# A change to a kernel

A Trainium2 kernel in raw Bass. Each change is traced through the code before it is run; then its result is given, and at the end why.

## The inputs

From the reference program:

~~~python
kernel_name = 'mk_xattn_seq_d1_seqx_r4_71cd49'
_drawn_inputs = setup_inputs
def setup_inputs(seed: int=0):
    np.random.seed(seed)
    _w = jnp.asarray
    def _rec_inputs():
        import jax
        import jax.numpy as jnp
        _rk = jax.random.key(seed)
        x = -0.000125 + 0.9999 * jax.random.normal(jax.random.fold_in(_rk, 1), (16, 112, 512), jnp.float32)
        _lenS = 112 - jax.random.randint(jax.random.fold_in(_rk, 7), (16,), 0, max(1, 112 // 4) + 1, jnp.int32)
        _lenS2 = 375 - jax.random.randint(jax.random.fold_in(_rk, 8), (16,), 0, max(1, 375 // 4) + 1, jnp.int32)
        _ctx_1024P = jax.random.normal(jax.random.fold_in(_rk, 11), (16, 16, 256), jnp.float32)
        _ctx_1024c = jax.random.dirichlet(jax.random.fold_in(_rk, 511), 0.3 * jnp.ones((16,), jnp.float32), (16, 375))
        _ctx_1024t = jnp.einsum('bsk,bkd->bsd', _ctx_1024c, _ctx_1024P)
        _ctx_1024t = _ctx_1024t * jax.lax.rsqrt(jnp.mean(jnp.square(_ctx_1024t)) + 1e-12) * 0.953939
        ctx_1024 = 4.13588e-05 + 0.999923 * (_ctx_1024t + 0.3 * jax.random.normal(jax.random.fold_in(_rk, 611), (16, 375, 256), jnp.float32))
        return (x, ctx_1024)
    x, ctx_1024 = _rec_inputs()
    def _L0_xattn_setup():
        import jax, jax.numpy as jnp
        import numpy as np
        EPS = 1e-06
        def _rmsnorm(x, w):
            var = jnp.mean(jnp.square(x), axis=-1, keepdims=True)
            return x * jax.lax.rsqrt(var + EPS) * w
        key = jax.random.key(seed)
        ks = jax.random.split(key, 6)
        B, N, M = (4, 1024, 512)
        d_model, memory_dim = (512, 256)
        hidden_states = jax.random.normal(ks[0], (B, N, d_model), dtype=jnp.float32)
        memory = jax.random.normal(ks[1], (B, M, memory_dim), dtype=jnp.float32)
        W_mem = jax.random.normal(ks[2], (d_model, memory_dim), dtype=jnp.float32) / np.sqrt(memory_dim)
        W_gate = jax.random.normal(ks[3], (d_model, 2 * d_model), dtype=jnp.float32) / np.sqrt(2 * d_model)
        b_gate = jax.random.normal(ks[4], (d_model,), dtype=jnp.float32) * 0.01
        norm_w = jnp.ones((d_model,), dtype=jnp.float32)
        return {'hidden_states': hidden_states, 'memory': memory, 'W_mem': W_mem, 'W_gate': W_gate, 'b_gate': b_gate, 'norm_w': norm_w}
    _L0_xattn_all = _L0_xattn_setup()
    _L0_xattn_in = {k: v for k, v in _L0_xattn_all.items() if k in ('W_mem', 'W_gate', 'b_gate', 'norm_w')}
    del _L0_xattn_all
    return {'x': x, 'ctx_1024': ctx_1024, 'L0_xattn_W_mem': _L0_xattn_in['W_mem'], 'L0_xattn_W_gate': _L0_xattn_in['W_gate'], 'L0_xattn_b_gate': _L0_xattn_in['b_gate'], 'L0_xattn_norm_w': _L0_xattn_in['norm_w']}
def setup_inputs(seed=0):
    import zlib
    import numpy as np
    out = dict(_drawn_inputs(seed))
    spreads = {'L0_xattn_norm_w': (1.0, 0.2)}
    factors = {'L0_xattn_b_gate': 50.776}
    for name, (base, spread) in spreads.items():
        noise = np.random.default_rng([zlib.crc32(name.encode()), seed]).standard_normal(out[name].shape)
        drawn = base * np.exp(spread * noise) if base else spread * noise
        out[name] = jnp.asarray(drawn.astype(out[name].dtype))
    for name, factor in factors.items():
        out[name] = (out[name] * factor).astype(out[name].dtype)
    return out
~~~

## The kernel

This version passes the check below.

~~~python
from contextlib import ExitStack
import concourse.bass as bass
from concourse import mybir
ALU = mybir.AluOpType
ACT = mybir.ActivationFunctionType
AX = mybir.AxisListType
F32 = mybir.dt.float32
F32R = mybir.dt.float32r
P = 128
B, N, M, D, E = 16, 112, 375, 512, 256
GROUP = 4
G = B // GROUP
NG = GROUP * N
KD, KE = D // P, E // P
MT = -(-M // P)
MROWS = [min(P, M - P * t) for t in range(MT)]
SCORE_SCALE = float(D) ** -0.5
EPS = 1e-6
def build(nc: bass.Bass, xT, memT, memN, w_mem, w_memT, w_gateT, vecs, outT):
    with ExitStack() as ctx:
        def sb(name, shape, dt=F32):
            return ctx.enter_context(nc.sbuf_tensor(name, shape, dt))
        def bank(name):
            return ctx.enter_context(nc.psum_tensor(name, [P, 512], F32))
        def sem(name):
            return ctx.enter_context(nc.semaphore(name))
        x = sb("x", [P, G, KD, NG])
        x_hi = sb("x_hi", [P, G, KD, NG], F32R)
        x_lo = sb("x_lo", [P, G, KD, NG], F32R)
        wq = sb("wq", [P, KD, E])
        wq_hi = sb("wq_hi", [P, KD, E], F32R)
        wq_lo = sb("wq_lo", [P, KD, E], F32R)
        wc = sb("wc", [P, KE, D])
        wc_hi = sb("wc_hi", [P, KE, D], F32R)
        wc_lo = sb("wc_lo", [P, KE, D], F32R)
        wg = sb("wg", [P, 2 * KD, D])
        wg_hi = sb("wg_hi", [P, KD, D], F32R)
        wg_lo = sb("wg_lo", [P, KD, D], F32R)
        ww_hi = sb("ww_hi", [P, KE, D], F32R)
        ww_lo = sb("ww_lo", [P, KE, D], F32R)
        bw = sb("bw", [P, 2 * KD])
        half_b = sb("half_b", [P, KD])
        ident = sb("ident", [N, N])
        mean_of = sb("mean_of", [P, P])
        mem_t = sb("mem_t", [P, GROUP, KE * M])
        mem_n = sb("mem_n", [P, GROUP, MT * E])
        qT = sb("qT", [P, KE, NG])
        neg_max = sb("neg_max", [P, 2])
        row_sum = sb("row_sum", [P, 2])
        row_inv = sb("row_inv", [P, 2])
        probs = sb("probs", [P, 2, M])
        probsT = sb("probsT", [P, 2, MT * N])
        aT_hi = sb("aT_hi", [P, 2, KE, NG], F32R)
        aT_lo = sb("aT_lo", [P, 2, KE, NG], F32R)
        gated = sb("gated", [P, 2, NG])
        squares = sb("squares", [P, 2, NG])
        sq_sum = sb("sq_sum", [P, NG])
        rstd = sb("rstd", [P, NG])
        eps = sb("eps", [P, 1])
        p_scores = bank("p_scores")
        p_probsT = bank("p_probsT")
        p_aT = bank("p_aT")
        p_q = bank("p_q")
        p_logit = [bank("p_logit0"), bank("p_logit1")]
        p_ctx = [bank("p_ctx0"), bank("p_ctx1")]
        ld_x = [sem(f"ld_x{g}") for g in range(G)]
        ld_wq, ld_wc, ld_wg1, ld_wg2, ld_bw = (sem(n) for n in ("ld_wq", "ld_wc", "ld_wg1", "ld_wg2", "ld_bw"))
        ld_memT = [sem(f"ld_memT{j}") for j in range(GROUP)]
        ld_memN = [sem(f"ld_memN{j}") for j in range(GROUP)]
        stored = sem("stored")
        zeroed, consts, bias_halved = sem("zeroed"), sem("consts"), sem("bias_halved")
        x0_hi, x0_lo, xs_hi, xs_lo = sem("x0_hi"), sem("x0_lo"), sem("xs_hi"), sem("xs_lo")
        wq_hi_ok, wq_lo_ok = sem("wq_hi_ok"), sem("wq_lo_ok")
        wc_hi_ok, wc_lo_ok = sem("wc_hi_ok"), sem("wc_lo_ok")
        wg_hi_ok, wg_lo_ok = sem("wg_hi_ok"), sem("wg_lo_ok")
        ww_made, ww_hi_ok, ww_lo_ok = sem("ww_made"), sem("ww_hi_ok"), sem("ww_lo_ok")
        q_made, q_ready = sem("q_made"), sem("q_ready")
        scores_made, max_made, exp_made, inv_made, probs_ready = (
            sem(n) for n in ("scores_made", "max_made", "exp_made", "inv_made", "probs_ready"))
        probsT_made, probsT_ready = sem("probsT_made"), sem("probsT_ready")
        aT_made, aT_hi_ready, aT_lo_ready = sem("aT_made"), sem("aT_hi_ready"), sem("aT_lo_ready")
        logit_made, ctx_made, tanh_made, gated_made, fused_made, sq_made = (
            sem(n) for n in ("logit_made", "ctx_made", "tanh_made", "gated_made", "fused_made", "sq_made"))
        sq_added = sem("sq_added")
        sq_sum_made, mean_made, rms_made, rstd_made, out_made = (
            sem(n) for n in ("sq_sum_made", "mean_made", "rms_made", "rstd_made", "out_made"))
        def f32(ap):
            return ap.bitcast(F32)
        block = ctx.enter_context(nc.Block())
        @block.sync
        def _(sp):
            def load_memory(b, j):
                sp.dma_start(mem_t[:, j, :], memT[b]).then_inc(ld_memT[j], 16)
                sp.dma_start(mem_n[:, j, :], memN[b]).then_inc(ld_memN[j], 16)
            sp.dma_start(wq[:, :, :], w_mem).then_inc(ld_wq, 16)
            sp.dma_start(x[:, 0], xT[0]).then_inc(ld_x[0], 16)
            load_memory(0, 0)
            sp.dma_start(wg[:, KD:], w_gateT[:, KD:]).then_inc(ld_wg2, 16)
            load_memory(1, 1)
            sp.dma_start(x[:, 1], xT[1]).then_inc(ld_x[1], 16)
            load_memory(2, 2)
            sp.dma_start(wg[:, 0:KD], w_gateT[:, 0:KD]).then_inc(ld_wg1, 16)
            load_memory(3, 3)
            sp.dma_start(wc[:, :, :], w_memT).then_inc(ld_wc, 16)
            sp.dma_start(bw[:, :], vecs).then_inc(ld_bw, 16)
            for g in range(2, G):
                sp.dma_start(x[:, g], xT[g]).then_inc(ld_x[g], 16)
            with sp.Fori(1, G) as g:
                for j in range(GROUP):
                    sp.wait_ge(aT_made, GROUP * g + (j - GROUP + 1))
                    load_memory(GROUP * g + j, j)
            with sp.Fori(0, G) as g:
                for c in range(KD):
                    sp.wait_ge(out_made, KD * g + c + 1)
                    sp.dma_start(outT[g, :, c], x[:, g, c]).then_inc(stored, 16)
            sp.wait_ge(stored, 16 * G * KD)
        @block.tensor
        def _(pe):
            def three(out, w_hi, w_lo, m_hi, m_lo, first, last):
                pe.matmul(out, w_hi, m_hi, start=first, stop=False)
                pe.matmul(out, w_lo, m_hi, start=False, stop=False)
                return pe.matmul(out, w_hi, m_lo, start=False, stop=last)
            def project_q(g):
                for e in range(KE):
                    if e:
                        pe.wait_ge(q_ready, KE * g + e)
                    for k in range(KD):
                        if e == 0:
                            split_x(g, k)
                        mm = three(p_q[:, 0:NG], wq_hi[:, k, e * P:(e + 1) * P], wq_lo[:, k, e * P:(e + 1) * P],
                                   x_hi[:, g, k], x_lo[:, g, k], k == 0, k == KD - 1)
                    mm.then_inc(q_made, 1)
            def split_x(g, k):
                if isinstance(g, int) and g == 0:
                    pe.wait_ge(x0_hi, k + 1)
                    pe.wait_ge(x0_lo, k + 1)
                elif k == 0:
                    pe.wait_ge(xs_lo, g)
            def score(b, j):
                pe.wait_ge(ld_memT[j], 16 * (b // GROUP + 1) if isinstance(b, int) else b * 4 + (16 - 4 * j))
                for e in range(KE):
                    mm = pe.matmul(p_scores[0:N, 0:M], qT[:, e, j * N:(j + 1) * N],
                                   mem_t[:, j, e * M:(e + 1) * M], start=(e == 0), stop=(e == KE - 1))
                mm.then_inc(scores_made, 1)
            def transpose_probs(b, j):
                pe.wait_ge(probs_ready, b + 1)
                for t in range(MT):
                    mm = pe.transpose(p_probsT[0:MROWS[t], t * N:(t + 1) * N],
                                      probs[0:N, j % 2, t * P:t * P + MROWS[t]], ident[:, :])
                mm.then_inc(probsT_made, 1)
            def attend(b, j):
                pe.wait_ge(probsT_ready, b + 1)
                pe.wait_ge(ld_memN[j], 16 * (b // GROUP + 1) if isinstance(b, int) else b * 4 + (16 - 4 * j))
                for e in range(KE):
                    for t in range(MT):
                        mm = pe.matmul(p_aT[:, e * N:(e + 1) * N],
                                       mem_n[0:MROWS[t], j, t * E + e * P:t * E + (e + 1) * P],
                                       probsT[0:MROWS[t], j % 2, t * N:(t + 1) * N],
                                       start=(t == 0), stop=(t == MT - 1))
                mm.then_inc(aT_made, 1)
            def logits_from_x(g, c, ks=range(KD)):
                for k in ks:
                    mm = three(p_logit[c % 2][:, 0:NG], wg_hi[:, k, c * P:(c + 1) * P],
                               wg_lo[:, k, c * P:(c + 1) * P], x_hi[:, g, k], x_lo[:, g, k], k == 0, False)
                return mm
            def logits_from_a(g, c, par):
                for e in range(KE):
                    mm = three(p_logit[c % 2][:, 0:NG], ww_hi[:, e, c * P:(c + 1) * P],
                               ww_lo[:, e, c * P:(c + 1) * P], aT_hi[:, par, e], aT_lo[:, par, e],
                               False, e == KE - 1)
                mm.then_inc(logit_made, 1)
            def context(g, c, par):
                for e in range(KE):
                    mm = three(p_ctx[c % 2][:, 0:NG], wc_hi[:, e, c * P:(c + 1) * P],
                               wc_lo[:, e, c * P:(c + 1) * P], aT_hi[:, par, e], aT_lo[:, par, e],
                               e == 0, e == KE - 1)
                mm.then_inc(ctx_made, 1)
            def mean_square(g):
                pe.wait_ge(sq_sum_made, g + 1)
                pe.matmul(p_logit[1][:, 0:NG], mean_of[:, :], sq_sum[:, :], start=True, stop=True).then_inc(mean_made, 1)
            pe.wait_ge(wq_hi_ok, 1)
            pe.wait_ge(wq_lo_ok, 1)
            project_q(0)
            for j in range(GROUP):
                if j == 0:
                    pe.wait_ge(q_ready, KE)
                else:
                    pe.wait_ge(exp_made, j)
                score(j, j)
                if j == 0:
                    pe.wait_ge(ld_wg2, 16)
                    for e in range(KE):
                        for k in range(KD):
                            mm = pe.matmul(p_ctx[e][:, 0:D], wq[:, k, e * P:(e + 1) * P], wg[:, KD + k],
                                           start=(k == 0), stop=(k == KD - 1))
                        mm.then_inc(ww_made, 1)
                    pe.wait_ge(consts, 2)
                transpose_probs(j, j)
                if j == GROUP - 1:
                    pe.wait_ge(wg_lo_ok, KD)
                    logits_from_x(0, 0)
                if j:
                    pe.wait_ge(aT_lo_ready, j)
                attend(j, j)
            pe.wait_ge(wc_lo_ok, KE)
            pe.wait_ge(ww_lo_ok, KE)
            with pe.Fori(1, G) as g:
                par = (g + 1) % 2
                for j in range(GROUP):
                    b = GROUP * g + j
                    if j == 0:
                        project_q(g)
                        pe.wait_ge(aT_lo_ready, GROUP * g)
                        logits_from_a(g - 1, j, par)
                        pe.wait_ge(q_ready, KE * g + KE)
                        score(b, j)
                        context(g - 1, j, par)
                        logits_from_x(g - 1, 1, range(0, KD // 2))
                        transpose_probs(b, j)
                        logits_from_x(g - 1, 1, range(KD // 2, KD))
                    else:
                        pe.wait_ge(exp_made, b)
                        score(b, j)
                        logits_from_a(g - 1, j, par)
                        if j >= 2:
                            pe.wait_ge(gated_made, KD * g + (j - 1 - KD))
                        context(g - 1, j, par)
                        transpose_probs(b, j)
                        pe.wait_ge(tanh_made, KD * g + (j - KD))
                        if j < GROUP - 1:
                            logits_from_x(g - 1, j + 1)
                        else:
                            logits_from_x(g, 0)
                    pe.wait_ge(aT_lo_ready, b)
                    attend(b, j)
                mean_square(g - 1)
            pe.wait_ge(aT_lo_ready, B)
            par = (G - 1) % 2
            for c in range(KD):
                logits_from_a(G - 1, c, par)
                if c >= 2:
                    pe.wait_ge(gated_made, KD * (G - 1) + c - 1)
                context(G - 1, c, par)
                if c < KD - 1:
                    if c == 0:
                        pe.wait_ge(rms_made, G - 1)
                    else:
                        pe.wait_ge(tanh_made, KD * (G - 1) + c)
                    logits_from_x(G - 1, c + 1)
            mean_square(G - 1)
        @block.scalar
        def _(act):
            def exponentials(b, j):
                act.wait_ge(max_made, b + 1)
                nc.scalar.activation(probs[0:N, j % 2], p_scores[0:N, 0:M], ACT.Exp, bias=neg_max[0:N, j % 2:j % 2 + 1],
                                     accum_out=row_sum[0:N, j % 2:j % 2 + 1]).then_inc(exp_made, 1)
            def read_q(g):
                for e in range(KE):
                    act.wait_ge(q_made, KE * g + e + 1)
                    nc.scalar.activation(qT[:, e], p_q[:, 0:NG], ACT.Copy, scale=SCORE_SCALE).then_inc(q_ready, 1)
            def high_a(b, j, par):
                act.wait_ge(aT_made, b + 1)
                nc.scalar.activation(aT_hi[:, par, :, j * N:(j + 1) * N],
                                     p_aT[:, 0:KE * N].rearrange("p (e n) -> p e n", e=KE),
                                     ACT.Copy).then_inc(aT_hi_ready, 1)
            def tanh(g, c):
                act.wait_ge(logit_made, KD * g + c + 1)
                nc.scalar.activation(gated[:, c % 2], p_logit[c % 2][:, 0:NG], ACT.Tanh, bias=half_b[:, c:c + 1],
                                     scale=0.5).then_inc(tanh_made, 1)
            def square(g, c):
                act.wait_ge(fused_made, KD * g + c + 1)
                nc.scalar.activation(squares[:, c % 2], x[:, g, c], ACT.Square).then_inc(sq_made, 1)
            def root(g):
                act.wait_ge(mean_made, g + 1)
                nc.scalar.activation(rstd[:, :], p_logit[1][:, 0:NG], ACT.Sqrt, bias=eps[:, 0:1]).then_inc(rms_made, 1)
            act.wait_ge(ld_wq, 16)
            nc.scalar.activation(wq_hi[:, :, :], wq[:, :, :], ACT.Copy).then_inc(wq_hi_ok, 1)
            act.wait_ge(ld_x[0], 16)
            for k in range(KD):
                nc.scalar.activation(x_hi[:, 0, k], x[:, 0, k], ACT.Copy).then_inc(x0_hi, 1)
            read_q(0)
            exponentials(0, 0)
            for e in range(KE):
                act.wait_ge(ww_made, e + 1)
                nc.scalar.activation(ww_hi[:, e], p_ctx[e][:, 0:D], ACT.Copy).then_inc(ww_hi_ok, 1)
            high_a(0, 0, 0)
            for j in range(1, GROUP):
                exponentials(j, j)
                if j == 1:
                    act.wait_ge(ld_wg1, 16)
                    for k in range(KD):
                        nc.scalar.activation(wg_hi[:, k], wg[:, k], ACT.Copy).then_inc(wg_hi_ok, 1)
                if j == 2:
                    act.wait_ge(ld_wc, 16)
                    for e in range(KE):
                        nc.scalar.activation(wc_hi[:, e], wc[:, e], ACT.Copy, scale=0.5).then_inc(wc_hi_ok, 1)
                high_a(j, j, 0)
            act.wait_ge(bias_halved, 2)
            with act.Fori(1, G) as g:
                for j in range(GROUP):
                    b = GROUP * g + j
                    if j == 0:
                        read_q(g)
                        tanh(g - 1, j)
                        exponentials(b, j)
                    else:
                        exponentials(b, j)
                        tanh(g - 1, j)
                    high_a(b, j, g % 2)
                    square(g - 1, j)
                root(g - 1)
            for c in range(KD):
                tanh(G - 1, c)
                square(G - 1, c)
            root(G - 1)
        @block.vector
        def _(dve):
            def low(out, whole, high, ready, done):
                if ready is not None:
                    dve.wait_ge(*ready)
                nc.vector.tensor_tensor(out, whole, f32(high), ALU.subtract).then_inc(done, 1)
            def neg_row_max(b, j):
                dve.wait_ge(scores_made, b + 1)
                nc.vector.tensor_reduce(neg_max[0:N, j % 2:j % 2 + 1], p_scores[0:N, 0:M], AX.X, ALU.max,
                                        negate=True).then_inc(max_made, 1)
            def normalise(b, j):
                dve.wait_ge(exp_made, b + 1)
                nc.vector.reciprocal(row_inv[0:N, j % 2:j % 2 + 1], row_sum[0:N, j % 2:j % 2 + 1]).then_inc(inv_made, 1)
                dve.wait_ge(inv_made, b + 1)
                nc.vector.tensor_scalar(probs[0:N, j % 2], probs[0:N, j % 2], row_inv[0:N, j % 2:j % 2 + 1], None,
                                        ALU.mult).then_inc(probs_ready, 1)
            def read_probsT(b, j):
                dve.wait_ge(probsT_made, b + 1)
                full = (MT - 1) * N
                nc.vector.tensor_copy(probsT[:, j % 2, 0:full], p_probsT[:, 0:full])
                nc.vector.tensor_copy(probsT[0:MROWS[-1], j % 2, full:], p_probsT[0:MROWS[-1], full:MT * N])\
                    .then_inc(probsT_ready, 1)
            def low_a(b, j, par):
                dve.wait_ge(aT_hi_ready, b + 1)
                low(aT_lo[:, par, :, j * N:(j + 1) * N], p_aT[:, 0:KE * N].rearrange("p (e n) -> p e n", e=KE),
                    aT_hi[:, par, :, j * N:(j + 1) * N], None, aT_lo_ready)
            def gate_context(g, c):
                dve.wait_ge(tanh_made, KD * g + c + 1)
                dve.wait_ge(ctx_made, KD * g + c + 1)
                nc.vector.scalar_tensor_tensor(out=gated[:, c % 2], in0=gated[:, c % 2], scalar=1.0,
                                               in1=p_ctx[c % 2][:, 0:NG], op0=ALU.add, op1=ALU.mult)\
                    .then_inc(gated_made, 1)
            def outputs(g):
                dve.wait_ge(rms_made, g + 1)
                nc.vector.reciprocal(rstd[:, :], rstd[:, :]).then_inc(rstd_made, 1)
                dve.wait_ge(rstd_made, g + 1)
                for c in range(KD):
                    nc.vector.scalar_tensor_tensor(out=x[:, g, c], in0=x[:, g, c], scalar=bw[:, KD + c:KD + c + 1],
                                                   in1=rstd[:, :], op0=ALU.mult, op1=ALU.mult).then_inc(out_made, 1)
            dve.wait_ge(wq_hi_ok, 1)
            low(wq_lo[:, :, :], wq[:, :, :], wq_hi[:, :, :], None, wq_lo_ok)
            for k in range(KD):
                low(x_lo[:, 0, k], x[:, 0, k], x_hi[:, 0, k], (x0_hi, k + 1), x0_lo)
            neg_row_max(0, 0)
            normalise(0, 0)
            read_probsT(0, 0)
            for e in range(KE):
                low(ww_lo[:, e], p_ctx[e][:, 0:D], ww_hi[:, e], (ww_hi_ok, e + 1), ww_lo_ok)
            low_a(0, 0, 0)
            for j in range(1, GROUP):
                neg_row_max(j, j)
                normalise(j, j)
                if j == 2:
                    for k in range(KD):
                        low(wg_lo[:, k], wg[:, k], wg_hi[:, k], (wg_hi_ok, k + 1), wg_lo_ok)
                read_probsT(j, j)
                low_a(j, j, 0)
            for e in range(KE):
                dve.wait_ge(wc_hi_ok, e + 1)
                nc.vector.scalar_tensor_tensor(out=wc_lo[:, e], in0=wc[:, e], scalar=0.5, in1=f32(wc_hi[:, e]),
                                               op0=ALU.mult, op1=ALU.subtract).then_inc(wc_lo_ok, 1)
            dve.wait_ge(ld_bw, 16)
            nc.vector.tensor_scalar(half_b[:, :], bw[:, 0:KD], 0.5, None, ALU.mult).then_inc(bias_halved, 1)
            nc.vector.memset(eps[:, :], EPS).then_inc(bias_halved, 1)
            with dve.Fori(1, G) as g:
                for j in range(GROUP):
                    b = GROUP * g + j
                    neg_row_max(b, j)
                    normalise(b, j)
                    gate_context(g - 1, j)
                    read_probsT(b, j)
                    low_a(b, j, g % 2)
                outputs(g - 1)
            for c in range(KD):
                gate_context(G - 1, c)
            outputs(G - 1)
        @block.gpsimd
        def _(pool):
            nc.gpsimd.memset(ident[:, :], 0.0).then_inc(zeroed, 1)
            pool.wait_ge(zeroed, 1)
            nc.gpsimd.affine_select(out=ident[:, :], in_=ident[:, :], compare_op=ALU.not_equal, fill=1.0, base=0,
                                    pattern=[[-1, N]], channel_multiplier=1).then_inc(consts, 1)
            nc.gpsimd.memset(mean_of[:, :], 1.0 / D).then_inc(consts, 1)
            for g in range(1, G):
                pool.wait_ge(ld_x[g], 16)
                nc.gpsimd.tensor_copy(x_hi[:, g], x[:, g]).then_inc(xs_hi, 1)
                pool.wait_ge(xs_hi, g)
                nc.gpsimd.tensor_tensor(x_lo[:, g], x[:, g], f32(x_hi[:, g]), ALU.subtract).then_inc(xs_lo, 1)
            def fuse(g, c):
                pool.wait_ge(gated_made, KD * g + c + 1)
                nc.gpsimd.tensor_tensor(x[:, g, c], x[:, g, c], gated[:, c % 2], ALU.add).then_inc(fused_made, 1)
                pool.wait_ge(sq_made, KD * g + c + 1)
                if c == 1:
                    nc.gpsimd.tensor_tensor(sq_sum[:, :], squares[:, 0], squares[:, 1], ALU.add).then_inc(sq_added, 1)
                if c > 1:
                    pool.wait_ge(sq_added, (KD - 2) * g + c - 1)
                    nc.gpsimd.tensor_tensor(sq_sum[:, :], sq_sum[:, :], squares[:, c % 2], ALU.add)\
                        .then_inc(sq_added if c < KD - 1 else sq_sum_made, 1)
            pool.wait_ge(x0_lo, KD)
            with pool.Fori(0, G) as g:
                for c in range(KD):
                    fuse(g, c)
_INS = ["x", "ctx_1024", "L0_xattn_W_mem", "L0_xattn_W_gate", "L0_xattn_b_gate", "L0_xattn_norm_w"]
def kernel(**inputs):
    import numpy as np
    import concourse.bacc as bacc
    from concourse.bass_utils import run_bass_kernel_spmd as run
    x, mem, w_mem, w_gate, b_gate, norm_w = (np.asarray(inputs[n]) for n in _INS)
    def lay(a):
        return np.ascontiguousarray(a)
    padded = np.zeros((B, MT * P, E), mem.dtype)
    padded[:, :M] = mem
    arrays = {
        "xT": lay(x.reshape(G, NG, KD, P).transpose(0, 3, 2, 1)),
        "memT": lay(mem.reshape(B, M, KE, P).transpose(0, 3, 2, 1)).reshape(B, P, KE * M),
        "memN": lay(padded.reshape(B, MT, P, E).transpose(0, 2, 1, 3)).reshape(B, P, MT * E),
        "w_mem": lay(w_mem.reshape(KD, P, E).transpose(1, 0, 2)),
        "w_memT": lay(w_mem.reshape(D, KE, P).transpose(2, 1, 0)),
        "w_gateT": lay(w_gate.reshape(D, 2 * KD, P).transpose(2, 1, 0)),
        "vecs": lay(np.concatenate([b_gate.reshape(KD, P), norm_w.reshape(KD, P)]).transpose()),
    }
    nc = bacc.Bacc("TRN2", target_bir_lowering=False, num_devices=1)
    args = [nc.dram_tensor(n, a.shape, mybir.dt.from_np(a.dtype), kind="ExternalInput").ap() for n, a in arrays.items()]
    out = nc.dram_tensor("outT", (G, P, KD, NG), F32, kind="ExternalOutput").ap()
    build(nc, *args, out)
    r = run(nc, [arrays], core_ids=[0])
    return r.results[0]["outT"].transpose(0, 3, 2, 1).reshape(B, N, D)
~~~

## The check

Each version is built for the chip and then run in the instruction-level simulator with its race detector on. The run must end, and the outputs must be finite and agree with the reference within bounds. A version can fail by a data race, a semaphore race, a deadlock, NaN or inf, wrong values, a read of memory that it has not written, or a refusal by the build. The simulator fills memory that was never written with NaN and refuses most reads of bytes that still belong to an earlier tile.

## Change 1, to the kernel above

~~~diff
--- before.py
+++ after.py
@@ -45,26 +45,32 @@
         mem_t = sb("mem_t", [P, GROUP, KE * M])
         mem_n = sb("mem_n", [P, GROUP, MT * E])
         qT = sb("qT", [P, KE, NG])
-        neg_max = sb("neg_max", [P, 2])
-        row_sum = sb("row_sum", [P, 2])
-        row_inv = sb("row_inv", [P, 2])
-        probs = sb("probs", [P, 2, M])
+        neg_max = sb("neg_max", [P, GROUP])
+        row_sum = sb("row_sum", [P, GROUP])
+        row_inv = sb("row_inv", [P, GROUP])
+        probs = sb("probs", [P, GROUP, M])
         probsT = sb("probsT", [P, 2, MT * N])
         aT_hi = sb("aT_hi", [P, 2, KE, NG], F32R)
         aT_lo = sb("aT_lo", [P, 2, KE, NG], F32R)
-        gated = sb("gated", [P, 2, NG])
-        squares = sb("squares", [P, 2, NG])
+        spent = wg[:, KD:].rearrange("p k d -> p (k d)")
+        gated = spent[:, 0:2 * NG].rearrange("p (s n) -> p s n", s=2)
+        squares = spent[:, 2 * NG:4 * NG].rearrange("p (s n) -> p s n", s=2)
         sq_sum = sb("sq_sum", [P, NG])
         rstd = sb("rstd", [P, NG])
         eps = sb("eps", [P, 1])
         p_scores = bank("p_scores")
         p_probsT = bank("p_probsT")
         p_aT = bank("p_aT")
-        p_q = bank("p_q")
+        p_q0 = bank("p_q0")
         p_logit = [bank("p_logit0"), bank("p_logit1")]
         p_ctx = [bank("p_ctx0"), bank("p_ctx1")]
-        ld_x = [sem(f"ld_x{g}") for g in range(G)]
-        ld_wq, ld_wc, ld_wg1, ld_wg2, ld_bw = (sem(n) for n in ("ld_wq", "ld_wc", "ld_wg1", "ld_wg2", "ld_bw"))
+        p_q = [p_q0, p_aT]
+        p_scores_first = [p_scores, p_ctx[0], p_ctx[1], p_logit[1]]
+        p_ww = [p_logit[0], p_q0]
+        ld_x = [sem(f"ld_x_{g}") for g in range(G)]
+        ld_x0 = [sem(f"ld_x0_{k}") for k in range(KD)]
+        ld_wq = [sem(f"ld_wq_{k}") for k in range(KD)]
+        ld_wc, ld_wg1, ld_wg2, ld_bw = (sem(n) for n in ("ld_wc", "ld_wg1", "ld_wg2", "ld_bw"))
         ld_memT = [sem(f"ld_memT{j}") for j in range(GROUP)]
         ld_memN = [sem(f"ld_memN{j}") for j in range(GROUP)]
         stored = sem("stored")
@@ -82,33 +88,36 @@
         logit_made, ctx_made, tanh_made, gated_made, fused_made, sq_made = (
             sem(n) for n in ("logit_made", "ctx_made", "tanh_made", "gated_made", "fused_made", "sq_made"))
         sq_added = sem("sq_added")
-        sq_sum_made, mean_made, rms_made, rstd_made, out_made = (
-            sem(n) for n in ("sq_sum_made", "mean_made", "rms_made", "rstd_made", "out_made"))
+        sq_sum_made, mean_made, log_made, rstd_made, out_made = (
+            sem(n) for n in ("sq_sum_made", "mean_made", "log_made", "rstd_made", "out_made"))
         def f32(ap):
             return ap.bitcast(F32)
         block = ctx.enter_context(nc.Block())
         @block.sync
         def _(sp):
-            def load_memory(b, j):
+            def load_memT(b, j):
                 sp.dma_start(mem_t[:, j, :], memT[b]).then_inc(ld_memT[j], 16)
+            def load_memN(b, j):
                 sp.dma_start(mem_n[:, j, :], memN[b]).then_inc(ld_memN[j], 16)
-            sp.dma_start(wq[:, :, :], w_mem).then_inc(ld_wq, 16)
-            sp.dma_start(x[:, 0], xT[0]).then_inc(ld_x[0], 16)
-            load_memory(0, 0)
+            for k in range(KD):
+                sp.dma_start(wq[:, k], w_mem[:, k]).then_inc(ld_wq[k], 16)
+                sp.dma_start(x[:, 0, k], xT[0, :, k]).then_inc(ld_x0[k], 16)
+            load_memT(0, 0)
             sp.dma_start(wg[:, KD:], w_gateT[:, KD:]).then_inc(ld_wg2, 16)
-            load_memory(1, 1)
-            sp.dma_start(x[:, 1], xT[1]).then_inc(ld_x[1], 16)
-            load_memory(2, 2)
+            for j in range(1, GROUP):
+                load_memT(j, j)
             sp.dma_start(wg[:, 0:KD], w_gateT[:, 0:KD]).then_inc(ld_wg1, 16)
-            load_memory(3, 3)
+            for j in range(GROUP):
+                load_memN(j, j)
             sp.dma_start(wc[:, :, :], w_memT).then_inc(ld_wc, 16)
             sp.dma_start(bw[:, :], vecs).then_inc(ld_bw, 16)
-            for g in range(2, G):
+            for g in range(1, G):
                 sp.dma_start(x[:, g], xT[g]).then_inc(ld_x[g], 16)
             with sp.Fori(1, G) as g:
                 for j in range(GROUP):
                     sp.wait_ge(aT_made, GROUP * g + (j - GROUP + 1))
-                    load_memory(GROUP * g + j, j)
+                    load_memT(GROUP * g + j, j)
+                    load_memN(GROUP * g + j, j)
             with sp.Fori(0, G) as g:
                 for c in range(KD):
                     sp.wait_ge(out_made, KD * g + c + 1)
@@ -120,33 +129,25 @@
                 pe.matmul(out, w_hi, m_hi, start=first, stop=False)
                 pe.matmul(out, w_lo, m_hi, start=False, stop=False)
                 return pe.matmul(out, w_hi, m_lo, start=False, stop=last)
-            def project_q(g):
-                for e in range(KE):
-                    if e:
-                        pe.wait_ge(q_ready, KE * g + e)
-                    for k in range(KD):
-                        if e == 0:
-                            split_x(g, k)
-                        mm = three(p_q[:, 0:NG], wq_hi[:, k, e * P:(e + 1) * P], wq_lo[:, k, e * P:(e + 1) * P],
-                                   x_hi[:, g, k], x_lo[:, g, k], k == 0, k == KD - 1)
-                    mm.then_inc(q_made, 1)
-            def split_x(g, k):
-                if isinstance(g, int) and g == 0:
-                    pe.wait_ge(x0_hi, k + 1)
-                    pe.wait_ge(x0_lo, k + 1)
-                elif k == 0:
-                    pe.wait_ge(xs_lo, g)
-            def score(b, j):
+            def q_part(g, e, k):
+                return three(p_q[e][:, 0:NG], wq_hi[:, k, e * P:(e + 1) * P], wq_lo[:, k, e * P:(e + 1) * P],
+                             x_hi[:, g, k], x_lo[:, g, k], k == 0, k == KD - 1)
+            def product_of_weights(e):
+                for k in range(KD):
+                    mm = pe.matmul(p_ww[e][:, 0:D], wq[:, k, e * P:(e + 1) * P], wg[:, KD + k],
+                                   start=(k == 0), stop=(k == KD - 1))
+                mm.then_inc(ww_made, 1)
+            def score(b, j, into=p_scores):
                 pe.wait_ge(ld_memT[j], 16 * (b // GROUP + 1) if isinstance(b, int) else b * 4 + (16 - 4 * j))
                 for e in range(KE):
-                    mm = pe.matmul(p_scores[0:N, 0:M], qT[:, e, j * N:(j + 1) * N],
+                    mm = pe.matmul(into[0:N, 0:M], qT[:, e, j * N:(j + 1) * N],
                                    mem_t[:, j, e * M:(e + 1) * M], start=(e == 0), stop=(e == KE - 1))
                 mm.then_inc(scores_made, 1)
             def transpose_probs(b, j):
                 pe.wait_ge(probs_ready, b + 1)
                 for t in range(MT):
                     mm = pe.transpose(p_probsT[0:MROWS[t], t * N:(t + 1) * N],
-                                      probs[0:N, j % 2, t * P:t * P + MROWS[t]], ident[:, :])
+                                      probs[0:N, j, t * P:t * P + MROWS[t]], ident[:, :])
                 mm.then_inc(probsT_made, 1)
             def attend(b, j):
                 pe.wait_ge(probsT_ready, b + 1)
@@ -178,27 +179,25 @@
             def mean_square(g):
                 pe.wait_ge(sq_sum_made, g + 1)
                 pe.matmul(p_logit[1][:, 0:NG], mean_of[:, :], sq_sum[:, :], start=True, stop=True).then_inc(mean_made, 1)
-            pe.wait_ge(wq_hi_ok, 1)
-            pe.wait_ge(wq_lo_ok, 1)
-            project_q(0)
-            for j in range(GROUP):
-                if j == 0:
-                    pe.wait_ge(q_ready, KE)
-                else:
-                    pe.wait_ge(exp_made, j)
-                score(j, j)
-                if j == 0:
-                    pe.wait_ge(ld_wg2, 16)
-                    for e in range(KE):
-                        for k in range(KD):
-                            mm = pe.matmul(p_ctx[e][:, 0:D], wq[:, k, e * P:(e + 1) * P], wg[:, KD + k],
-                                           start=(k == 0), stop=(k == KD - 1))
-                        mm.then_inc(ww_made, 1)
-                    pe.wait_ge(consts, 2)
+            for k in range(KD):
+                pe.wait_ge(wq_lo_ok, k + 1)
+                pe.wait_ge(x0_lo, k + 1)
+                for e in range(KE):
+                    mm = q_part(0, e, k)
+                    if k == KD - 1:
+                        mm.then_inc(q_made, 1)
+            pe.wait_ge(ld_wg2, 16)
+            product_of_weights(0)
+            pe.wait_ge(q_ready, KE)
+            for j in range(GROUP):
+                score(j, j, p_scores_first[j])
+            product_of_weights(1)
+            pe.wait_ge(consts, 2)
+            pe.wait_ge(ww_lo_ok, 1)
+            for j in range(GROUP):
                 transpose_probs(j, j)
-                if j == GROUP - 1:
-                    pe.wait_ge(wg_lo_ok, KD)
-                    logits_from_x(0, 0)
+                pe.wait_ge(wg_lo_ok, j + 1)
+                logits_from_x(0, 0, [j])
                 if j:
                     pe.wait_ge(aT_lo_ready, j)
                 attend(j, j)
@@ -206,19 +205,24 @@
             pe.wait_ge(ww_lo_ok, KE)
             with pe.Fori(1, G) as g:
                 par = (g + 1) % 2
+                pe.wait_ge(xs_lo, g)
+                for e in range(KE):
+                    if e:
+                        pe.wait_ge(aT_lo_ready, GROUP * g)
+                    for k in range(KD):
+                        mm = q_part(g, e, k)
+                    mm.then_inc(q_made, 1)
                 for j in range(GROUP):
                     b = GROUP * g + j
                     if j == 0:
-                        project_q(g)
-                        pe.wait_ge(aT_lo_ready, GROUP * g)
-                        logits_from_a(g - 1, j, par)
+                        logits_from_a(g - 1, 0, par)
                         pe.wait_ge(q_ready, KE * g + KE)
                         score(b, j)
-                        context(g - 1, j, par)
+                        context(g - 1, 0, par)
                         logits_from_x(g - 1, 1, range(0, KD // 2))
                         transpose_probs(b, j)
                         logits_from_x(g - 1, 1, range(KD // 2, KD))
-                    else:
+                    elif j < GROUP - 1:
                         pe.wait_ge(exp_made, b)
                         score(b, j)
                         logits_from_a(g - 1, j, par)
@@ -227,13 +231,19 @@
                         context(g - 1, j, par)
                         transpose_probs(b, j)
                         pe.wait_ge(tanh_made, KD * g + (j - KD))
-                        if j < GROUP - 1:
-                            logits_from_x(g - 1, j + 1)
-                        else:
-                            logits_from_x(g, 0)
+                        logits_from_x(g - 1, j + 1)
+                    else:
+                        logits_from_a(g - 1, j, par)
+                        pe.wait_ge(gated_made, KD * g + (j - 1 - KD))
+                        context(g - 1, j, par)
+                        pe.wait_ge(exp_made, b)
+                        score(b, j)
+                        pe.wait_ge(tanh_made, KD * g + (j - KD))
+                        logits_from_x(g, 0)
+                        transpose_probs(b, j)
+                        mean_square(g - 1)
                     pe.wait_ge(aT_lo_ready, b)
                     attend(b, j)
-                mean_square(g - 1)
             pe.wait_ge(aT_lo_ready, B)
             par = (G - 1) % 2
             for c in range(KD):
@@ -243,21 +253,21 @@
                 context(G - 1, c, par)
                 if c < KD - 1:
                     if c == 0:
-                        pe.wait_ge(rms_made, G - 1)
+                        pe.wait_ge(log_made, G - 1)
                     else:
                         pe.wait_ge(tanh_made, KD * (G - 1) + c)
                     logits_from_x(G - 1, c + 1)
             mean_square(G - 1)
         @block.scalar
         def _(act):
-            def exponentials(b, j):
+            def exponentials(b, j, scores=p_scores):
                 act.wait_ge(max_made, b + 1)
-                nc.scalar.activation(probs[0:N, j % 2], p_scores[0:N, 0:M], ACT.Exp, bias=neg_max[0:N, j % 2:j % 2 + 1],
-                                     accum_out=row_sum[0:N, j % 2:j % 2 + 1]).then_inc(exp_made, 1)
+                nc.scalar.activation(probs[0:N, j], scores[0:N, 0:M], ACT.Exp, bias=neg_max[0:N, j:j + 1],
+                                     accum_out=row_sum[0:N, j:j + 1]).then_inc(exp_made, 1)
             def read_q(g):
                 for e in range(KE):
                     act.wait_ge(q_made, KE * g + e + 1)
-                    nc.scalar.activation(qT[:, e], p_q[:, 0:NG], ACT.Copy, scale=SCORE_SCALE).then_inc(q_ready, 1)
+                    nc.scalar.activation(qT[:, e], p_q[e][:, 0:NG], ACT.Copy, scale=SCORE_SCALE).then_inc(q_ready, 1)
             def high_a(b, j, par):
                 act.wait_ge(aT_made, b + 1)
                 nc.scalar.activation(aT_hi[:, par, :, j * N:(j + 1) * N],
@@ -269,46 +279,57 @@
                                      scale=0.5).then_inc(tanh_made, 1)
             def square(g, c):
                 act.wait_ge(fused_made, KD * g + c + 1)
+                if c >= 2:
+                    act.wait_ge(sq_added, (KD - 2) * g + 1)
                 nc.scalar.activation(squares[:, c % 2], x[:, g, c], ACT.Square).then_inc(sq_made, 1)
             def root(g):
                 act.wait_ge(mean_made, g + 1)
-                nc.scalar.activation(rstd[:, :], p_logit[1][:, 0:NG], ACT.Sqrt, bias=eps[:, 0:1]).then_inc(rms_made, 1)
-            act.wait_ge(ld_wq, 16)
-            nc.scalar.activation(wq_hi[:, :, :], wq[:, :, :], ACT.Copy).then_inc(wq_hi_ok, 1)
-            act.wait_ge(ld_x[0], 16)
-            for k in range(KD):
+                nc.scalar.activation(rstd[:, :], p_logit[1][:, 0:NG], ACT.Ln, bias=eps[:, 0:1]).then_inc(log_made, 1)
+                act.wait_ge(log_made, g + 1)
+                nc.scalar.activation(rstd[:, :], rstd[:, :], ACT.Exp, scale=-0.5).then_inc(rstd_made, 1)
+            for k in range(KD):
+                act.wait_ge(ld_wq[k], 16)
+                nc.scalar.activation(wq_hi[:, k], wq[:, k], ACT.Copy).then_inc(wq_hi_ok, 1)
+                act.wait_ge(ld_x0[k], 16)
                 nc.scalar.activation(x_hi[:, 0, k], x[:, 0, k], ACT.Copy).then_inc(x0_hi, 1)
             read_q(0)
-            exponentials(0, 0)
-            for e in range(KE):
+            def high_ww(e):
                 act.wait_ge(ww_made, e + 1)
-                nc.scalar.activation(ww_hi[:, e], p_ctx[e][:, 0:D], ACT.Copy).then_inc(ww_hi_ok, 1)
-            high_a(0, 0, 0)
-            for j in range(1, GROUP):
-                exponentials(j, j)
+                nc.scalar.activation(ww_hi[:, e], p_ww[e][:, 0:D], ACT.Copy).then_inc(ww_hi_ok, 1)
+            high_ww(0)
+            for j in range(GROUP):
+                exponentials(j, j, p_scores_first[j])
+            act.wait_ge(ld_wg1, 16)
+            for k in range(KD):
+                nc.scalar.activation(wg_hi[:, k], wg[:, k], ACT.Copy).then_inc(wg_hi_ok, 1)
+            high_ww(1)
+            for j in range(GROUP):
+                high_a(j, j, 0)
                 if j == 1:
-                    act.wait_ge(ld_wg1, 16)
-                    for k in range(KD):
-                        nc.scalar.activation(wg_hi[:, k], wg[:, k], ACT.Copy).then_inc(wg_hi_ok, 1)
-                if j == 2:
                     act.wait_ge(ld_wc, 16)
                     for e in range(KE):
                         nc.scalar.activation(wc_hi[:, e], wc[:, e], ACT.Copy, scale=0.5).then_inc(wc_hi_ok, 1)
-                high_a(j, j, 0)
+            for g in range(1, G):
+                act.wait_ge(ld_x[g], 16)
+                nc.scalar.activation(x_hi[:, g], x[:, g], ACT.Copy).then_inc(xs_hi, 1)
             act.wait_ge(bias_halved, 2)
             with act.Fori(1, G) as g:
+                read_q(g)
                 for j in range(GROUP):
                     b = GROUP * g + j
-                    if j == 0:
-                        read_q(g)
+                    if 0 < j < GROUP - 1:
+                        exponentials(b, j)
+                        tanh(g - 1, j)
+                    else:
                         tanh(g - 1, j)
                         exponentials(b, j)
+                    if j < GROUP - 1:
+                        high_a(b, j, g % 2)
+                        square(g - 1, j)
                     else:
-                        exponentials(b, j)
-                        tanh(g - 1, j)
-                    high_a(b, j, g % 2)
-                    square(g - 1, j)
-                root(g - 1)
+                        square(g - 1, j)
+                        root(g - 1)
+                        high_a(b, j, g % 2)
             for c in range(KD):
                 tanh(G - 1, c)
                 square(G - 1, c)
@@ -319,15 +340,15 @@
                 if ready is not None:
                     dve.wait_ge(*ready)
                 nc.vector.tensor_tensor(out, whole, f32(high), ALU.subtract).then_inc(done, 1)
-            def neg_row_max(b, j):
+            def neg_row_max(b, j, scores=p_scores):
                 dve.wait_ge(scores_made, b + 1)
-                nc.vector.tensor_reduce(neg_max[0:N, j % 2:j % 2 + 1], p_scores[0:N, 0:M], AX.X, ALU.max,
+                nc.vector.tensor_reduce(neg_max[0:N, j:j + 1], scores[0:N, 0:M], AX.X, ALU.max,
                                         negate=True).then_inc(max_made, 1)
             def normalise(b, j):
                 dve.wait_ge(exp_made, b + 1)
-                nc.vector.reciprocal(row_inv[0:N, j % 2:j % 2 + 1], row_sum[0:N, j % 2:j % 2 + 1]).then_inc(inv_made, 1)
+                nc.vector.reciprocal(row_inv[0:N, j:j + 1], row_sum[0:N, j:j + 1]).then_inc(inv_made, 1)
                 dve.wait_ge(inv_made, b + 1)
-                nc.vector.tensor_scalar(probs[0:N, j % 2], probs[0:N, j % 2], row_inv[0:N, j % 2:j % 2 + 1], None,
+                nc.vector.tensor_scalar(probs[0:N, j], probs[0:N, j], row_inv[0:N, j:j + 1], None,
                                         ALU.mult).then_inc(probs_ready, 1)
             def read_probsT(b, j):
                 dve.wait_ge(probsT_made, b + 1)
@@ -345,31 +366,31 @@
                 nc.vector.scalar_tensor_tensor(out=gated[:, c % 2], in0=gated[:, c % 2], scalar=1.0,
                                                in1=p_ctx[c % 2][:, 0:NG], op0=ALU.add, op1=ALU.mult)\
                     .then_inc(gated_made, 1)
+                dve.wait_ge(gated_made, KD * g + c + 1)
+                nc.vector.tensor_tensor(x[:, g, c], x[:, g, c], gated[:, c % 2], ALU.add).then_inc(fused_made, 1)
             def outputs(g):
-                dve.wait_ge(rms_made, g + 1)
-                nc.vector.reciprocal(rstd[:, :], rstd[:, :]).then_inc(rstd_made, 1)
                 dve.wait_ge(rstd_made, g + 1)
                 for c in range(KD):
                     nc.vector.scalar_tensor_tensor(out=x[:, g, c], in0=x[:, g, c], scalar=bw[:, KD + c:KD + c + 1],
                                                    in1=rstd[:, :], op0=ALU.mult, op1=ALU.mult).then_inc(out_made, 1)
-            dve.wait_ge(wq_hi_ok, 1)
-            low(wq_lo[:, :, :], wq[:, :, :], wq_hi[:, :, :], None, wq_lo_ok)
-            for k in range(KD):
+            for k in range(KD):
+                low(wq_lo[:, k], wq[:, k], wq_hi[:, k], (wq_hi_ok, k + 1), wq_lo_ok)
                 low(x_lo[:, 0, k], x[:, 0, k], x_hi[:, 0, k], (x0_hi, k + 1), x0_lo)
-            neg_row_max(0, 0)
-            normalise(0, 0)
-            read_probsT(0, 0)
-            for e in range(KE):
-                low(ww_lo[:, e], p_ctx[e][:, 0:D], ww_hi[:, e], (ww_hi_ok, e + 1), ww_lo_ok)
-            low_a(0, 0, 0)
-            for j in range(1, GROUP):
-                neg_row_max(j, j)
+            def low_ww(e):
+                low(ww_lo[:, e], p_ww[e][:, 0:D], ww_hi[:, e], (ww_hi_ok, e + 1), ww_lo_ok)
+            low_ww(0)
+            neg_row_max(0, 0, p_scores_first[0])
+            for j in range(GROUP):
+                if j < GROUP - 1:
+                    neg_row_max(j + 1, j + 1, p_scores_first[j + 1])
                 normalise(j, j)
-                if j == 2:
-                    for k in range(KD):
-                        low(wg_lo[:, k], wg[:, k], wg_hi[:, k], (wg_hi_ok, k + 1), wg_lo_ok)
+            for k in range(KD):
+                low(wg_lo[:, k], wg[:, k], wg_hi[:, k], (wg_hi_ok, k + 1), wg_lo_ok)
+            for j in range(GROUP):
                 read_probsT(j, j)
                 low_a(j, j, 0)
+                if j == 0:
+                    low_ww(1)
             for e in range(KE):
                 dve.wait_ge(wc_hi_ok, e + 1)
                 nc.vector.scalar_tensor_tensor(out=wc_lo[:, e], in0=wc[:, e], scalar=0.5, in1=f32(wc_hi[:, e]),
@@ -380,9 +401,14 @@
             with dve.Fori(1, G) as g:
                 for j in range(GROUP):
                     b = GROUP * g + j
-                    neg_row_max(b, j)
-                    normalise(b, j)
-                    gate_context(g - 1, j)
+                    if j < GROUP - 1:
+                        neg_row_max(b, j)
+                        normalise(b, j)
+                        gate_context(g - 1, j)
+                    else:
+                        gate_context(g - 1, j)
+                        neg_row_max(b, j)
+                        normalise(b, j)
                     read_probsT(b, j)
                     low_a(b, j, g % 2)
                 outputs(g - 1)
@@ -397,24 +423,19 @@
                                     pattern=[[-1, N]], channel_multiplier=1).then_inc(consts, 1)
             nc.gpsimd.memset(mean_of[:, :], 1.0 / D).then_inc(consts, 1)
             for g in range(1, G):
-                pool.wait_ge(ld_x[g], 16)
-                nc.gpsimd.tensor_copy(x_hi[:, g], x[:, g]).then_inc(xs_hi, 1)
                 pool.wait_ge(xs_hi, g)
                 nc.gpsimd.tensor_tensor(x_lo[:, g], x[:, g], f32(x_hi[:, g]), ALU.subtract).then_inc(xs_lo, 1)
-            def fuse(g, c):
-                pool.wait_ge(gated_made, KD * g + c + 1)
-                nc.gpsimd.tensor_tensor(x[:, g, c], x[:, g, c], gated[:, c % 2], ALU.add).then_inc(fused_made, 1)
+            def add_squares(g, c):
                 pool.wait_ge(sq_made, KD * g + c + 1)
                 if c == 1:
                     nc.gpsimd.tensor_tensor(sq_sum[:, :], squares[:, 0], squares[:, 1], ALU.add).then_inc(sq_added, 1)
-                if c > 1:
+                else:
                     pool.wait_ge(sq_added, (KD - 2) * g + c - 1)
                     nc.gpsimd.tensor_tensor(sq_sum[:, :], sq_sum[:, :], squares[:, c % 2], ALU.add)\
                         .then_inc(sq_added if c < KD - 1 else sq_sum_made, 1)
-            pool.wait_ge(x0_lo, KD)
             with pool.Fori(0, G) as g:
-                for c in range(KD):
-                    fuse(g, c)
+                for c in range(1, KD):
+                    add_squares(g, c)
 _INS = ["x", "ctx_1024", "L0_xattn_W_mem", "L0_xattn_W_gate", "L0_xattn_b_gate", "L0_xattn_norm_w"]
 def kernel(**inputs):
     import numpy as np
~~~

### Trace

1. The diff, hunk by hunk.
- Buffers: `neg_max`, `row_sum`, `row_inv` and `probs` grow from 2 to 4 slots. `gated` and `squares` become views of `wg[:, KD:]`.
- Banks: `p_q = [p_q0, p_aT]`; `p_scores_first` borrows `p_ctx[0]`, `p_ctx[1]`, `p_logit[1]`; `p_ww` is `p_logit[0]`, `p_q0`.
- Semaphores: `ld_x0[k]` and `ld_wq[k]` are new, and `log_made` replaces `rms_made`.
- SP: the first loads go per k, and memT and memN are split.
- PE: the prologue is regrouped, q is interleaved over e, and j=3 and `mean_square` are reordered.
- ACT: `square` waits on `sq_added`; `root` is Ln then Exp; x_hi for g>=1 moves here.
- DVE: the residual add moves here, the reciprocal of `rstd` goes, and j=3 is reordered.
- Pool: only x_lo and the square sums remain.

2. Overlay size and first write. `wg[:, KD:]` holds 4*512 = 2048 words per partition, contiguous; `gated` takes 0:896 and `squares` 896:1792. SBUF use falls: -7168 bytes for the two buffers, +3000 for `probs`. Could tanh(0,0) overwrite weights still being read? The only readers are the two `product_of_weights` calls. ACT passes `high_ww(1)`, which waits `ww_made` 2, before the loop, and the PE waited `ld_wg2`. wg_hi and wg_lo touch only k<KD. Closed.

3. Prologue q. PE waits `wq_lo_ok` k+1 and `x0_lo` k+1; DVE's lows waited `wq_hi_ok` and `x0_hi`, so the high halves and the DMAs are ordered through them. The two open groups lie in different banks, so neither start flag clears the other's bits (the PSUM page of the Trainium skill gives the zero region as one bank). `q_made` gets one increment per e at k=3, in order, and `read_q(0)` waits 1 and 2.

4. Borrowed banks in the prologue.
- `product_of_weights(0)` writes p_logit[0], fresh. Its readers are high_ww(0) and low_ww(0); PE waits `ww_lo_ok` 1 before `logits_from_x(0, 0, [j])` starts there. Only j=0 sets start, and nothing else enters the bank until `logits_from_a(0,0)`.
- `product_of_weights(1)` writes p_q0 after `q_ready` 2. It is read by high_ww(1) and low_ww(1); the next write is q_part(1,0,0), after `ww_lo_ok` 2.
- p_aT holds q for e=1; attend(0) follows `q_ready` 2.
- Scores 1, 2, 3 sit in p_ctx[0], p_ctx[1], p_logit[1]. DVE reads, then ACT after `max_made`. Each transpose needs `probs_ready`, which follows `exp_made`, so all are drained before context(0,0) or logits_from_x(0,1).

5. Does the prologue cycle? DVE order: low_ww(0), max 0, max 1, normalise 0, max 2, normalise 1, max 3, normalise 2, normalise 3, wg lows, then read_probsT and low_a with low_ww(1) after j=0. ACT: high_ww(0), exps 0..3, wg_hi, high_ww(1), high_a 0, 1, wc_hi, 2, 3. PE issues all four scores and product 1 without needing an exp. transpose 0 needs normalise 0, `logits_from_x(0,0,[0])` needs wg_lo 0, and attend 0 needs read_probsT 0; low_a 0 needs high_a 0, which needs `aT_made` 1. The rest advances likewise. probsT slot 0 is rewritten at j=2 after `probsT_made` 3, and attend 0 precedes that transpose on PE, whose matmuls complete in program order by the Trainium skill's TensorE page. No cycle.

6. x for g>=1. ACT waits `ld_x[g]`, writes x_hi, increments `xs_hi`; Pool waits `xs_hi` g, writes x_lo, increments `xs_lo`; PE waits `xs_lo` g at the loop top. SP has issued those loads before its waiting loop. `ld_x[0]` is unused, harmless. Does the DVE's write of x[:, g, c] race Pool's or ACT's read? It follows `tanh_made`, which follows logits of g, which follow `xs_lo` g. For g=0 ACT's read precedes `x0_hi`, and DVE's own read precedes `x0_lo` 4, which PE waited for before the logits that `tanh_made` follows. Removing `pool.wait_ge(x0_lo, KD)` leaves no Pool use of x[:, 0]. Closed.

7. q in the loop. At g=1, q_part e=0 writes p_q0; e=1 waits `aT_lo_ready` 4, so high_a and low_a of batch 3 have read p_aT. attend(4) follows `q_ready` 4, so p_aT has been read out. qT is rewritten after `q_made`, which is behind all older scores on PE. The dropped wait before `logits_from_a` is the same `aT_lo_ready` wait, now inside e=1. At g=3 the value is 12.

8. j=3 at g=1, b=7. PE: logits_from_a(0,3), `gated_made` 2, context into p_ctx[1] (last read by gate 1), `exp_made` 7, score, `tanh_made` 3, logits_from_x(1,0) into p_logit[0] (tanh 2 has read it), transpose 7, mean_square(0), attend 7.
DVE: gate_context(0,3) needs logits and context, both already issued; then max 7, normalise 7. ACT: tanh 3, exp 7, square 3, root, high_a 7. square 3 needs `fused_made` 4, available before max 7. Pool then gives `sq_sum_made` 1, PE gives `mean_made` 1, root runs, and attend 7 needs `probsT_ready` 8, `aT_lo_ready` 7 and `ld_memN[3]` 32. No engine waits on something behind itself.

9. p_logit[1] around the mean. mean_square(0) follows `sq_sum_made` 1, hence square 3 and tanh 3. Is Ln's read over before logits_from_x(1,1)? ACT waits `log_made`, runs Exp, then high_a(7); PE waits `aT_lo_ready` 8 at g=2. In the tail PE waits `log_made` 3. Closed.

10. Slot reuse in `gated`. tanh(c) is always after square(c-1) on ACT, which waited for fused c-1, so DVE's read of slot c%2 at c-2 is over. DVE waits its own `gated_made` 4g+c+1 before the add, covering the read-after-write.

11. `squares`. Per g, `sq_added` gains 2 (c=1 and c=2) and `sq_sum_made` 1. square(g,2) and square(g,3) wait 2g+1, met only after the c=1 add has read both slots. Pool c=2 waits 2g+1, c=3 waits 2g+2. At g=3: 7 and 8. square(g+1,0) follows root(g), whose `mean_made` follows `sq_sum_made` g+1; that also orders rewriting sq_sum after the PE read. No cycle: the c=1 add needs only `sq_made` 4g+2. The skipped c=0 wait is covered, as ACT's FIFO increments in order.

12. `rstd`. ACT Ln of the mean plus eps, a positive argument; `eps` is covered by `bias_halved` 2. `act.wait_ge(log_made, g + 1)` separates the in-place pair, and exp(-0.5 ln v) is 1/sqrt(v). DVE waits `rstd_made` g+1. root(g+1) needs `fused_made` entries that DVE issues after outputs(g), so the old rstd is read first. Writes of x in outputs follow ACT's squares.

13. Other operands. Pool touches no PSUM. DVE's new add has SBUF inputs starting at partition 0, the same quadrant. The 4-slot statistics are rewritten four batches later, behind waits that follow their readers: `exp_made` for `neg_max`, `max_made` for `row_sum`, `probsT_made` for `row_inv`. SP reloads slot j after `aT_made`, later than its score and attend; `ld_memT` at b=4g+j is still 16g+16.
Tail: `gated_made` 12+c-1 and `tanh_made` 12+c protect the bank pairs; mean_square(3) follows all squares.

14. Nothing found breaks ordering, counts, space or arithmetic. The riskiest access is the mean in p_logit[1] moved ahead of attend, closed by root preceding `high_a(b, j, g % 2)` and PE's `aT_lo_ready` wait. Next is the `squares` reuse, closed by `act.wait_ge(sq_added, (KD - 2) * g + 1)`. The forecast is a pass.

Verdict before the run: it passes the check (chance of passing: 88 in 100).

### Result

The version passed the check.

## Why change 1 passed

A near version failed with a data race:

~~~text
RaceCondition: Single-core race (core 0)
WRITE(wg) without proper synchronization with prior op READ(wg) which is Pool instruction #12, but this WRITE is only synchronized with Pool instructions through #9.
Prior Instruction I-1239 :  PL TensorTensor wait:S[sq_made]>=R[Pool_tmp_1236] out=[dt.float32@sq_sum_set:[[448, 128], [1, 448]]] in=[dt.float32@wg_set+2944:[[4096, 128], [1, 448]], dt.float32@wg_set+3392:[[4096, 128], [1, 448]]] op=AluOpType.add  update:S[sq_added]++1
[cut]
~~~

From that version to this one:

~~~diff
--- before.py
+++ after.py
@@ -280,4 +280,6 @@
             def square(g, c):
                 act.wait_ge(fused_made, KD * g + c + 1)
+                if c >= 2:
+                    act.wait_ge(sq_added, (KD - 2) * g + 1)
                 nc.scalar.activation(squares[:, c % 2], x[:, g, c], ACT.Square).then_inc(sq_made, 1)
             def root(g):
~~~

The easiest place to break was the two-slot reuse of `squares`. In the passing kernel before the change, `fuse` ran on Pool: the residual add for c=2 came after the c=1 sum in Pool's order, so the `fused_made` count that `square` awaited also put it behind that sum's read of both slots.

The change moves the residual add, and its `fused_made`, to the DVE. That count then says nothing about Pool's c=1 sum of the same group. `act.wait_ge(sq_added, (KD - 2) * g + 1)` restores the order: `sq_added` reaches 2g+1 only when the c=1 sum of group g is complete. It covers c=2 (slot 0) and c=3 (slot 1). For c=0 and c=1 of the next group, `root(g)` comes earlier on ACT, and its `mean_made` follows `sq_sum_made`.

The near version lacks only this wait. Its message names the read: the Pool add writing `sq_sum` from `wg` offsets 2944 and 3392, which are 2048+896 and 2048+1344, the two `squares` slots, and incrementing `sq_added`. The write is cut; it is likely ACT's `Square` at c=2. The rule, that a write needs an order after the earlier read, comes from the message.

On a chip. No chip run of this version is shown, and a pass in the simulator leaves that open.

The trace in hindsight. The forecast was right. Step 11 decided it: it derives the `sq_added` counts (two per group, the wait at 2g+1, 7 and 8 for the last group's Pool waits) and names the c=1 sum as the reader of both slots, which is the read in the near version's message. Step 14 ranks that reuse second, behind the mean in `p_logit[1]`. One line is false, without effect on the verdict: step 1 says that only x_lo and the square sums remain on Pool, but Pool also still fills `ident` and `mean_of`. The pass settles, for the simulator, the doubts about the borrowed banks, the overlay on `wg`, and the moved `mean_square`.

To carry over. When an elementwise step and its semaphore move to another engine, check which other buffers that semaphore also ordered through the old engine's instruction order, and where nothing else orders a reused slot behind its actual last reader, give it a wait on that reader.
